# A change to a kernel

A Trainium2 kernel in raw Bass. Each change is traced through the code before it is run; then its result is given, and at the end why.

## The inputs

From the reference program:

~~~python
kernel_name = 'mk_flamingo_gated_d1_seqx_r8_243b42'
~~~

The reference program's inputs, by name, type and shape:

~~~text
x: float32 [8, 128, 512]
ctx_4096: float32 [8, 128, 512]
g_xattn: float32 [1]
g_ffn: float32 [1]
L0_xattn_Wq: float32 [512, 512]
L0_xattn_bq: float32 [512]
L0_xattn_Wk: float32 [512, 128]
L0_xattn_bk: float32 [128]
L0_xattn_Wv: float32 [512, 128]
L0_xattn_bv: float32 [128]
L0_xattn_Wo: float32 [512, 512]
L0_xattn_bo: float32 [512]
L0_ffn_w1: float32 [1792, 512]
L0_ffn_w1_scale: float32 [14, 4]
L0_ffn_w3: float32 [1792, 512]
L0_ffn_w3_scale: float32 [14, 4]
L0_ffn_w2: float32 [512, 1792]
L0_ffn_w2_scale: float32 [4, 14]
~~~

## The kernel

This version passes the check below. Parts that the changes do not touch are left out, as marked.

~~~python
from contextlib import ExitStack
import concourse.bass as bass
from concourse import mybir
F32 = mybir.dt.float32
F32R = mybir.dt.float32r
F16 = mybir.dt.float16
BF16 = mybir.dt.bfloat16
ALU = mybir.AluOpType
ACT = mybir.ActivationFunctionType
AX = mybir.AxisListType
P = 128
NBATCH = 8
DM = 512
KB = DM // P
HEADS = 32
KVH = 8
GJ = HEADS // KVH
DH = DM // HEADS
KVD = KVH * DH
PAIRS = KVH // 2
ROWS = 96
VC = 3 * DH + 1
FF = 1792
NCH = FF // P
HALVES = 2
HT = NBATCH // HALVES
TOK = HT * P
W13 = 2 * KB * P
CW = W13 + DM
NSC = CW // P
CHUNKS = HALVES * NCH
NRAW = 3
NEARLY = 5
NE, NL = 4, 4
EPS = 1e-5
SCALE = DH ** -0.5
KV0, Q0, O0 = 0, KB * 2 * KVD, KB * 2 * KVD + KB * DM
PW = O0 + KB * DM
QH = Q0 + KB * DM // 2
BQ, BK, BO = 0, DM, DM + 2 * KVD
BIAS = BO + DM
GATE, SC = BIAS, BIAS + 2
SMALL = SC + NCH * NSC
def build(nc, x, ctxt, wproj, small, wff, out):
    with ExitStack() as ctx:
        def sb(name, shape, dt=F32):
            return ctx.enter_context(nc.sbuf_tensor(name, shape, dt))
        def sem(name):
            return ctx.enter_context(nc.semaphore(name))
        def need(eng, s, n):
            if isinstance(n, int) and n <= 0:
                return
            eng.wait_ge(s, n)
        def r32(ap):
            return ap.bitcast(F32)
        X = sb("X", [P, NBATCH, DM])
# ... lines 57 to 59 left out
        tg = sb("tg", [P, 2])
        w13H = sb("w13H", [P, 2, W13], F32R)
        w13L = sb("w13L", [P, 2, W13], F32R)
        ps = ctx.enter_context(nc.psum_tensor("ps", [P, 8, 512], F32))
        W0, W1, W2, PVB = (ps[:, 4 + i, :] for i in range(4))
        G = (ps[:, 2, :], W0)
        U = (ps[:, 3, :], W2)
        Y = (ps[:, 0, :], ps[:, 1, :], PVB, W1)
        att = ctx.enter_context(ExitStack())
        def sa(name, shape, dt=F32):
            return att.enter_context(nc.sbuf_tensor(name, shape, dt))
        raw = sa("raw", [P, PW])
        WpH = sa("WpH", [P, PW], F32R)
        WpL = sa("WpL", [P, PW], F32R)
        PH = sa("PH", [P, KVH, GJ * P], F16)
        PL = sa("PL", [P, NL, GJ * P], F16)
        Vp = sa("Vp", [P, NBATCH, KVH, VC + 1], BF16)
        on = sa("on", [P, HEADS, DH])
# ... lines 78 to 90 left out
        xn = sa("xn", [P, DM])
        aTL = sa("aTL", [P, DM], F32R)
        x2n = sa("x2n", [P, DM])
        E = sa("E", [P, NE, GJ * P])
# ... lines 95 to 98 left out
        brow = sa("brow", [P, BIAS], F32R)
        st1, mv1, ve1, rs1 = sa("st1", [P, 6]), sa("mv1", [P, 2]), sa("ve1", [P, 1]), sa("rs1", [P, 1])
        st2, mv2, ve2, rs2 = sa("st2", [P, 6]), sa("mv2", [P, 2]), sa("ve2", [P, 1]), sa("rs2", [P, 1])
        mx = sa("mx", [P, PAIRS, GJ, 2])
        Mtok = sa("Mtok", [P, PAIRS, GJ, 2, 2], F32R)
        vres = sa("vres", [P, KVH, DH])
        rden = sa("rden", [P, HEADS])
        att.close()
        wres = sb("wres", [P, NCH, CW])
        w2H = sb("w2H", [P, 2, DM], F32R)
        w2L = sb("w2L", [P, 2, DM], F32R)
        T = sb("T", [P, 2, TOK])
        A = sb("A", [P, 2, TOK])
# ... lines 112 to 123 left out
        stats1, mean1, ve1_ok, rs1_ok, xn_ok = (sem(n) for n in ("stats1", "mean1", "ve1_ok", "rs1_ok", "xn_ok"))
        stats2, mean2, ve2_ok, rs2_ok, x2n_ok = (sem(n) for n in ("stats2", "mean2", "ve2_ok", "rs2_ok", "x2n_ok"))
# ... lines 126 to 129 left out
        v1_ok, r1_ok, v2_ok, v3_ok = sem("v1_ok"), sem("r1_ok"), sem("v2_ok"), sem("v3_ok")
        kst_ps, kst_ok, qst_ps, qst_ok = sem("kst_ps"), sem("kst_ok"), sem("qst_ps"), sem("qst_ok")
        s_ps, max_ok, mH_ok, mL_ok = sem("s_ps"), sem("max_ok"), sem("mH_ok"), sem("mL_ok")
        mT_ps, mrows = sem("mT_ps"), sem("mrows")
        st_ps, exp_ok, pL_ok = sem("st_ps"), sem("exp_ok"), sem("pL_ok")
        pv_ps, pv_read, on_ok = sem("pv_ps"), sem("pv_read"), sem("on_ok")
        aT_ps, aTH_ok, aTL_ok = sem("aT_ps"), sem("aTH_ok"), sem("aTL_ok")
        o_ps, x2_ok, xcopy_ok = sem("o_ps"), sem("x2_ok"), sem("xcopy_ok")
        x2T_ps, x2H_ok, x2L_ok = sem("x2T_ps"), sem("x2H_ok"), sem("x2L_ok")
        scaled = sem("scaled")
        w13H_ok, w13L_ok, w2H_ok, w2L_ok = sem("w13H_ok"), sem("w13L_ok"), sem("w2H_ok"), sem("w2L_ok")
        g_ps, u_ps, t_ok, a_ok, h_ok, hH_ok, hL_ok = (sem(n) for n in ("g_ps", "u_ps", "t_ok", "a_ok", "h_ok", "hH_ok", "hL_ok"))
        y_used = sem("y_used")
        y_ps, fin_ok, out_done = sem("y_ps"), sem("fin_ok"), sem("out_done")
        block = ctx.enter_context(nc.Block())
        def last(i):
            return isinstance(i, int) and i == NBATCH - 1
        def attention(eng, step):
            for i in (-1, 0):
                step(i, i + 2, i + 1, i if i > -1 else None, None)
            with eng.Fori(1, NBATCH - 2) as i:
                step(i, i + 2, i + 1, i, i - 1)
            for i in (NBATCH - 2, NBATCH - 1):
                step(i, None, i + 1 if i < NBATCH - 1 else None, i, i - 1)
        def feed_forward(eng, ffn):
            for h in range(HALVES):
                c0 = h * NCH
                if h:
                    ffn(h, c0, 0, 0, 1)
                ffn(h, c0 + 1, 1, 1, 2 if h else None)
                with eng.Fori(1, NCH // 2 - 1) as p:
                    ffn(h, c0 + 2 * p, 2 * p, 0, 2 * p + 1)
                    ffn(h, c0 + 2 * p + 1, 2 * p + 1, 1, 2 * p + 2)
                ffn(h, c0 + NCH - 2, NCH - 2, 0, NCH - 1)
                ffn(h, c0 + NCH - 1, NCH - 1, 1, 0 if h < HALVES - 1 else None)
        @block.sync
        def _(sp):
            sp.dma_start(xn[:], x[0]).then_inc(x_in, 16)
            sp.dma_start(raw[:, KV0:Q0], wproj[:, KV0:Q0]).then_inc(wkv_in, 16)
            sp.dma_start(raw[:, Q0:QH], wproj[:, Q0:QH]).then_inc(wq_in, 16)
            sp.dma_start(raw[:, QH:O0], wproj[:, QH:O0]).then_inc(wq2_in, 16)
            sp.dma_start(browf[0:33, :], small[:, 0:BIAS].broadcast_to([33, BIAS])).then_inc(bias_in, 16)
            sp.wait_ge(xT_ps, 1)
            sp.dma_start(xn[:], x[1]).then_inc(x_in, 16)
            sp.dma_start(raw[:, O0:PW], wproj[:, O0:PW]).then_inc(wo_in, 16)
            sp.wait_ge(ctL_ok, 1)
            sp.dma_start(ct[:], ctxt[1]).then_inc(ct_in, 16)
            sp.dma_start(gsc[:], small[:, GATE:SMALL].broadcast_to([P, SMALL - GATE])).then_inc(gsc_in, 16)
            sp.dma_start(X[:], x.rearrange("b p n -> p b n")).then_inc(xres_in, 16)
            with sp.Fori(2, NBATCH) as b:
                sp.wait_ge(ctL_ok, b)
                sp.dma_start(ct[:], ctxt[b]).then_inc(ct_in, 16)
                sp.wait_ge(xT_ps, b)
                sp.dma_start(xn[:], x[b]).then_inc(x_in, 16)
            sp.wait_ge(wpL_ok, 3)
            sp.wait_ge(woL_ok, 1)
# ... lines 186 to 200 left out
        def _(pool):
# ... lines 202 to 217 left out
            pool.memset(unit[:], 1.0).then_inc(consts, 1)
            pool.memset(Vp[:, :, :, 3 * DH:VC], 1.0).then_inc(consts, 1)
            pool.wait_ge(consts, 11)
            pool.wait_ge(ve1_ok, 1)
            pool.tensor_tensor(rs1[:], ve1[:], neghalf[:], ALU.pow).then_inc(rs1_ok, 1)
            pool.wait_ge(ctH_ok, 1)
            pool.tensor_tensor(ctL[:], ct[:], r32(ctH[:]), ALU.subtract).then_inc(ctL_ok, 1)
            def scale(c):
                w = wres[:, c, :].rearrange("p (a n) -> p a n", n=P)
                v = gsc[:, 2 + c * NSC:2 + (c + 1) * NSC].unsqueeze(2).broadcast_to([P, NSC, P])
                pool.wait_ge(wff_in[c], 16)
                pool.tensor_tensor(w, w, v, ALU.mult).then_inc(scaled, 1)
            def step(i, a, f, b, l):
                def low(g):
                    pool.wait_ge(exp_ok, 2 * (8 * b + g + 1))
                    need(pool, pv_ps, 8 * b + g - NL + 1)
                    pool.tensor_tensor(PL[:, g % NL, :], E[:, g % NE, :], PH[:, g, :], ALU.subtract).then_inc(pL_ok, 1)
                if a is not None:
                    pool.wait_ge(ct_in, 16 * (a + 1))
                    need(pool, kv_ps, a)
                    pool.tensor_tensor(ctH[:], ct[:], unit[:].broadcast_to([P, DM]), ALU.mult).then_inc(ctH_ok, 1)
                if isinstance(i, int) and i >= NBATCH - 2:
                    if i == NBATCH - 2:
                        pool.wait_ge(gsc_in, 16)
                    scale(i - NBATCH + 2)
                if b is not None:
                    low(0)
                    low(1)
                if a is not None:
                    need(pool, xn_ok, a)
                    pool.wait_ge(ve1_ok, a + 1)
                    pool.tensor_tensor(rs1[:], ve1[:], neghalf[:], ALU.pow).then_inc(rs1_ok, 1)
                if b is not None:
                    low(2)
                    low(3)
                    low(4)
                if l is not None:
                    need(pool, x2n_ok, l)
                    pool.wait_ge(ve2_ok, l + 1)
                    pool.tensor_tensor(rs2[:], ve2[:], neghalf[:], ALU.pow).then_inc(rs2_ok, 1)
                if b is not None:
                    low(5)
                if a is not None:
                    pool.wait_ge(ctH_ok, a + 1)
                    pool.tensor_tensor(ctL[:], ct[:], r32(ctH[:]), ALU.subtract).then_inc(ctL_ok, 1)
                if isinstance(i, int) and i == -1:
                    pool.wait_ge(wpH_ok, 4)
                    pool.tensor_tensor(WpL[:, O0:PW], raw[:, O0:PW], r32(WpH[:, O0:PW]), ALU.subtract).then_inc(woL_ok, 1)
                if b is not None:
                    low(6)
                    low(7)
            attention(pool, step)
            scale(2)
            pool.wait_ge(ve2_ok, NBATCH)
            pool.wait_ge(x2n_ok, NBATCH - 1)
            pool.tensor_tensor(rs2[:], ve2[:], neghalf[:], ALU.pow).then_inc(rs2_ok, 1)
            for c in range(3, NCH):
                scale(c)
        @block.scalar
        def _(act):
            act.dma_start(ct[:], ctxt[0]).then_inc(ct_in, 16)
            def weights_high(s, c0, c1):
                act.wait_ge(s, 16)
                act.activation(WpH[:, c0:c1], raw[:, c0:c1], ACT.Copy).then_inc(wpH_ok, 1)
            def x_high(a):
                act.wait_ge(xT_ps, a + 1)
                need(act, q_ps, a)
                act.activation(xTH[:], W1, ACT.Copy).then_inc(xTH_ok, 1)
            def k_high(a):
                act.wait_ge(kv_ps, a + 1)
                need(act, ktokL, 2 * a)
                for gg in range(2):
                    act.activation(Ktok[:, :, gg, 0:2, gg, :],
                                   W0[:, 0:KVD].rearrange("p (a g d) -> p a g d", a=PAIRS, g=2)[:, :, gg, :]
                                   .unsqueeze(2).broadcast_to([P, PAIRS, 2, DH]), ACT.Copy).then_inc(ktokH, 1)
            def q_high(a):
                act.wait_ge(q_ps, a + 1)
                need(act, qst_ps, 4 * a)
                need(act, qtokL, a)
                act.activation(Qtok[:, :, 0:3:2, :], W2.rearrange("p (a d) -> p a d", d=32)
                               .unsqueeze(2).broadcast_to([P, PAIRS * GJ, 2, 32]), ACT.Copy).then_inc(qtokH, 1)
            def o_high(l):
                act.wait_ge(aT_ps, l + 1)
                need(act, o_ps, l)
                act.activation(aTH[:], W1, ACT.Copy).then_inc(aTH_ok, 1)
            def x2_high(l):
                act.wait_ge(x2T_ps, l + 1)
                act.activation(x2H[:, :, bass.ds(l * P, P)], W1.rearrange("p (k n) -> p k n", k=KB),
                               ACT.Copy).then_inc(x2H_ok, 1)
            def split13(c, n, s):
                act.wait_ge(scaled, n + 1)
                need(act, u_ps, c - 1)
                act.activation(w13H[:, s, :], wres[:, n, 0:W13], ACT.Copy).then_inc(w13H_ok, 1)
# ... lines 311 to 319 left out
            q_high(0)
            def step(i, a, f, b, l):
                def exps(g):
                    act.wait_ge(st_ps, 8 * b + g + 1)
                    need(act, pL_ok, 8 * b + g - NE + 1)
                    act.activation(E[:, g % NE, :], ps[:, g % 2, :], ACT.Exp, scale=SCALE).then_inc(exp_ok, 1)
                    need(act, pv_ps, 8 * b + g - KVH + 1)
                    act.activation(PH[:, g, :], ps[:, g % 2, :], ACT.Exp, scale=SCALE).then_inc(exp_ok, 1)
                def stack_k(h):
                    act.wait_ge(kst_ps, 4 * f + h + 1)
                    act.activation(Kst[0:ROWS, h, :, :], W0[0:ROWS, 0:2 * P].rearrange("p (g k) -> p g k", g=2),
                                   ACT.Copy).then_inc(kst_ok, 1)
                def stack_q(h):
                    act.wait_ge(qst_ps, 4 * f + h + 1)
                    act.activation(Qst[0:ROWS, h, :], W1[0:ROWS, :], ACT.Copy).then_inc(qst_ok, 1)
                def max_rows(n, h):
                    act.wait_ge(mT_ps, 4 * n + h + 1)
                    act.activation(Qst[ROWS:ROWS + 4, h, :], (W1 if h == 1 else W0)[0:4, :], ACT.Copy).then_inc(mrows, 1)
                if b is not None:
                    max_rows(b, 1)
# ... lines 340 to 384 left out
                if isinstance(i, int) and i == -1:
                    act.wait_ge(gsc_in, 16)
                    act.activation(tg[:], gsc[:, 0:2], ACT.Tanh).then_inc(tanhg, 1)
                if a is not None:
                    k_high(a)
            attention(act, step)
            def tanh(c, s):
                act.wait_ge(g_ps, c + 1)
                need(act, a_ok, c - 1)
                act.activation(T[:, s, :], G[s], ACT.Tanh, scale=0.5).then_inc(t_ok, 1)
            def w2_high(h, c, n, s):
                need(act, y_used, c - 1 - h)
                act.activation(w2H[:, s, :], wres[:, n, W13:CW], ACT.Copy).then_inc(w2H_ok, 1)
            def h_high(c, s):
                act.wait_ge(h_ok, c + 1)
                act.activation(hH[:, s, :], hf[:, s, :], ACT.Copy).then_inc(hH_ok, 1)
            def ffn(h, c, n, s, ahead):
                if ahead is not None:
                    split13(c + 1, ahead, 1 - s)
                tanh(c, s)
                w2_high(h, c, n, s)
                h_high(c, s)
# ... lines 407 to 418 left out
        def _(dve):
            dve.memset(r32(Ktok[:]), 0.0).then_inc(zeros, 1)
            dve.memset(r32(Qst[ROWS:P, 0:2, :]), 0.0).then_inc(zeros, 1)
            def weights_low(n, c0, c1):
                dve.wait_ge(wpH_ok, n)
                dve.tensor_tensor(WpL[:, c0:c1], raw[:, c0:c1], r32(WpH[:, c0:c1]), ALU.subtract).then_inc(wpL_ok, 1)
            def stats(a):
                dve.wait_ge(x_in, 16 * (a + 1))
                dve.bn_stats(st1[:], xn[:]).then_inc(stats1, 1)
                dve.wait_ge(stats1, a + 1)
            def variance(a):
                dve.bn_aggr(mv1[:], st1[:]).then_inc(mean1, 1)
            def epsilon(a):
                dve.wait_ge(mean1, a + 1)
                dve.tensor_scalar(ve1[:], mv1[:, 1:2], EPS, None, ALU.add).then_inc(ve1_ok, 1)
            def normalise(a):
                dve.wait_ge(rs1_ok, a + 1)
                dve.tensor_scalar(xn[:], xn[:], mv1[:, 0:1], rs1[:, 0:1], ALU.subtract, ALU.mult).then_inc(xn_ok, 1)
            def x_low(a):
                dve.wait_ge(xTH_ok, a + 1)
                dve.tensor_tensor(xTL[:], W1, r32(xTH[:]), ALU.subtract).then_inc(xTL_ok, 1)
            def k_low(a):
                dve.wait_ge(ktokH, 2 * a + 2)
                for gg in range(2):
                    dve.tensor_tensor(Ktok[:, :, gg, 2, gg, :],
                                      W0[:, 0:KVD].rearrange("p (a g d) -> p a g d", a=PAIRS, g=2)[:, :, gg, :],
                                      r32(Ktok[:, :, gg, 0, gg, :]), ALU.subtract).then_inc(ktokL, 1)
            def v_first(a):
                dve.tensor_copy(Vp[:, a, :, 0:DH], W0[:, KVD:2 * KVD].rearrange("p (g d) -> p g d", g=KVH)).then_inc(v1_ok, 1)
            def v_rest(a):
                dve.wait_ge(v1_ok, a + 1)
                dve.tensor_tensor(vres[:], W0[:, KVD:2 * KVD].rearrange("p (g d) -> p g d", g=KVH), Vp[:, a, :, 0:DH],
                                  ALU.subtract).then_inc(r1_ok, 1)
            def q_low(a):
                dve.wait_ge(qtokH, a + 1)
                dve.tensor_tensor(Qtok[:, :, 1, :], W2.rearrange("p (a d) -> p a d", d=32),
                                  r32(Qtok[:, :, 0, :]), ALU.subtract).then_inc(qtokL, 1)
            def pv_reduce(b, q):
                dve.wait_ge(pv_ps, 8 * b + 2 * q + 2)
                if q == 0:
                    need(dve, aT_ps, b)
                v = PVB[:, 0:8 * VC].rearrange("p (h c) -> p h c", c=VC)
                dve.tensor_reduce(on[:, 8 * q:8 * q + 8, :], v[:, :, 0:3 * DH].rearrange("p h (t d) -> p h d t", t=3),
                                  AX.X, ALU.add).then_inc(pv_read, 1)
                dve.reciprocal(rden[:, 8 * q:8 * q + 8], v[:, :, 3 * DH]).then_inc(pv_read, 1)
            def pv_norm(b, q):
                o = on[:, 8 * q:8 * q + 8, :]
                dve.wait_ge(pv_read, 2 * (4 * b + q) + 2)
                dve.tensor_tensor(o, o, rden[:, 8 * q:8 * q + 8].unsqueeze(2).broadcast_to([P, 8, DH]),
                                  ALU.mult).then_inc(on_ok, 1)
            def max_reduce(f, h):
                dve.wait_ge(s_ps, 4 * f + h + 1)
                dve.tensor_reduce(mx[:, h, :, :], ps[:, 2:4, :].rearrange("p b (j g k) -> p (b j) g k", j=2, g=2),
                                  AX.X, ALU.max).then_inc(max_ok, 1)
            def max_high(f, h):
                dve.wait_ge(max_ok, 4 * f + h + 1)
                need(dve, mT_ps, 4 * (f - 1) + h + 1)
                dve.tensor_scalar(Mtok[:, h, :, :, 0], mx[:, h, :, :], -1.0, None, ALU.mult).then_inc(mH_ok, 1)
            def max_low(f, h):
                dve.wait_ge(mH_ok, 4 * f + h + 1)
                dve.scalar_tensor_tensor(out=Mtok[:, h, :, :, 1], in0=mx[:, h, :, :], scalar=-1.0,
                                         in1=r32(Mtok[:, h, :, :, 0]), op0=ALU.mult, op1=ALU.subtract).then_inc(mL_ok, 1)
            def attention_low(l):
                dve.wait_ge(aTH_ok, l + 1)
                dve.tensor_tensor(aTL[:], W1, r32(aTH[:]), ALU.subtract).then_inc(aTL_ok, 1)
            def residual(l):
                dve.wait_ge(o_ps, l + 1)
                if isinstance(l, int) and l == 0:
                    dve.wait_ge(xres_in, 16)
                    dve.wait_ge(tanhg, 1)
                need(dve, x2T_ps, l)
                dve.scalar_tensor_tensor(out=x2n[:], in0=W2, scalar=tg[:, 0:1], in1=X[:, l, :],
                                         op0=ALU.mult, op1=ALU.add).then_inc(x2_ok, 1)
            def statistics2(l):
                dve.wait_ge(x2_ok, l + 1)
                dve.bn_stats(st2[:], x2n[:]).then_inc(stats2, 1)
                dve.wait_ge(stats2, l + 1)
            def keep_x2(l):
                dve.tensor_copy(X[:, l, :], x2n[:]).then_inc(xcopy_ok, 1)
            def variance2(l):
                dve.bn_aggr(mv2[:], st2[:]).then_inc(mean2, 1)
            def epsilon2(l):
                dve.wait_ge(mean2, l + 1)
                dve.tensor_scalar(ve2[:], mv2[:, 1:2], EPS, None, ALU.add).then_inc(ve2_ok, 1)
            def normalise2(l):
                dve.wait_ge(rs2_ok, l + 1)
                dve.wait_ge(xcopy_ok, l + 1)
                dve.tensor_scalar(x2n[:], x2n[:], mv2[:, 0:1], rs2[:, 0:1], ALU.subtract, ALU.mult).then_inc(x2n_ok, 1)
            def x2_low(l):
                dve.wait_ge(x2H_ok, l + 1)
                dve.tensor_tensor(x2L[:, :, bass.ds(l * P, P)], W1.rearrange("p (k n) -> p k n", k=KB),
                                  r32(x2H[:, :, bass.ds(l * P, P)]), ALU.subtract).then_inc(x2L_ok, 1)
            def split13(c, n, s):
                dve.wait_ge(w13H_ok, c + 1)
                dve.tensor_tensor(w13L[:, s, :], wres[:, n, 0:W13], r32(w13H[:, s, :]), ALU.subtract).then_inc(w13L_ok, 1)
            dve.wait_ge(consts, 8)
            dve.tensor_copy(identr[:], ident[:]).then_inc(selrows, 1)
            dve.tensor_copy(ones[:], one2[:]).then_inc(selrows, 1)
            stats(0)
            variance(0)
            epsilon(0)
            dve.memset(r32(Qst[ROWS:P, 2:4, :]), 0.0).then_inc(zeros, 1)
            normalise(0)
            weights_low(1, KV0, Q0)
            weights_low(2, Q0, QH)
            x_low(0)
            weights_low(3, QH, O0)
            dve.wait_ge(browH_ok, 1)
            dve.tensor_tensor(brow[32:33, :], browf[32:33, :], r32(brow[32:33, :]), ALU.subtract).then_inc(brow_ok, 1)
            k_low(0)
            v_first(0)
            v_rest(0)
            dve.wait_ge(consts, 11)
            dve.tensor_copy(Kst[ROWS:P, :, :, :], sel[ROWS:P, :, :].unsqueeze(1)
                            .broadcast_to([P - ROWS, PAIRS, 2, P])).then_inc(selrows, 1)
            q_low(0)
            def step(i, a, f, b, l):
# ... lines 536 to 539 left out
                    max_reduce(b, 3)
                if a is not None:
                    stats(a)
                if l is not None:
                    attention_low(l)
                if f is not None:
                    dve.wait_ge(r1_ok, f + 1)
                    dve.tensor_copy(Vp[:, f, :, DH:2 * DH], vres[:]).then_inc(v2_ok, 1)
                if b is not None:
                    max_high(b, 3)
                if a is not None:
                    variance(a)
                    epsilon(a)
                if b is not None:
                    max_low(b, 3)
                if isinstance(i, int) and i == NBATCH - 2:
                    split13(0, 0, 0)
                if a is not None:
                    normalise(a)
                if f is not None:
                    max_reduce(f, 0)
                if b is not None:
                    pv_reduce(b, 0)
                if a is not None:
                    x_low(a)
                if f is not None:
                    dve.wait_ge(v2_ok, f + 1)
                    dve.tensor_tensor(Vp[:, f, :, 2 * DH:3 * DH], vres[:], Vp[:, f, :, DH:2 * DH], ALU.subtract).then_inc(v3_ok, 1)
                if l is not None:
                    residual(l)
                    statistics2(l)
# ... lines 571 to 575 left out
                    max_low(f, 0)
                if l is not None:
                    epsilon2(l)
                    keep_x2(l)
                if b is not None:
                    pv_reduce(b, 1)
                if l is not None:
                    normalise2(l)
                if f is not None:
                    max_reduce(f, 1)
                    max_high(f, 1)
                if b is not None:
                    pv_norm(b, 0)
                if l is not None:
                    x2_low(l)
                if f is not None:
                    max_low(f, 1)
                if b is not None:
                    pv_norm(b, 1)
                    pv_reduce(b, 2)
                if f is not None:
                    max_reduce(f, 2)
                if b is not None:
                    pv_norm(b, 2)
                if a is not None:
                    q_low(a)
                    k_low(a)
                if f is not None:
                    max_high(f, 2)
                if a is not None:
                    v_first(a)
                if f is not None:
                    max_low(f, 2)
                if a is not None:
                    v_rest(a)
            attention(dve, step)
            def final(h):
                for t in range(HT):
                    n = h * HT + t
                    dve.wait_ge(y_ps, n + 1)
                    dve.scalar_tensor_tensor(out=X[:, n, :], in0=Y[t], scalar=tg[:, 1:2], in1=X[:, n, :],
                                             op0=ALU.mult, op1=ALU.add).then_inc(fin_ok, 1)
            def silu(c, s):
                dve.wait_ge(t_ok, c + 1)
                need(dve, h_ok, c - 1)
                dve.scalar_tensor_tensor(out=A[:, s, :], in0=T[:, s, :], scalar=1.0, in1=G[s],
                                         op0=ALU.add, op1=ALU.mult).then_inc(a_ok, 1)
            def gated(c, s):
                dve.wait_ge(u_ps, c + 1)
                dve.wait_ge(a_ok, c + 1)
                need(dve, hL_ok, c - 1)
                dve.scalar_tensor_tensor(out=hf[:, s, :], in0=A[:, s, :], scalar=0.5, in1=U[s],
                                         op0=ALU.mult, op1=ALU.mult).then_inc(h_ok, 1)
            def w2_low(c, n, s):
                dve.wait_ge(w2H_ok, c + 1)
                dve.tensor_tensor(w2L[:, s, :], wres[:, n, W13:CW], r32(w2H[:, s, :]), ALU.subtract).then_inc(w2L_ok, 1)
            def h_low(c, s):
                dve.wait_ge(hH_ok, c + 1)
                dve.tensor_tensor(hL[:, s, :], hf[:, s, :], r32(hH[:, s, :]), ALU.subtract).then_inc(hL_ok, 1)
            def ffn(h, c, n, s, ahead):
                if ahead is not None:
                    split13(c + 1, ahead, 1 - s)
                if isinstance(c, int) and c == NCH:
                    final(0)
                silu(c, s)
                gated(c, s)
                w2_low(c, n, s)
                h_low(c, s)
# ... lines 644 to 650 left out
            w2_low(0, 0, 0)
            residual(l)
            statistics2(l)
            keep_x2(l)
            variance2(l)
            epsilon2(l)
            h_low(0, 0)
            normalise2(l)
            split13(2, 2, 0)
            x2_low(l)
            feed_forward(dve, ffn)
            final(1)
        @block.tensor
        def _(pe):
            def three(out_ap, aH, aL, bH, bL, start, stop):
                pe.matmul(out_ap, aH, bH, start=start, stop=False)
                pe.matmul(out_ap, aH, bL, start=False, stop=False)
                return pe.matmul(out_ap, aL, bH, start=False, stop=stop)
            def turn(out_ap, in_ap):
                if in_ap.dtype == F32R:
                    return pe.matmul(out_ap.bitcast(F32R), in_ap, identr[:], start=True, stop=True, is_transpose=True)
                return pe.matmul(out_ap, in_ap, ident[:], start=True, stop=True, is_transpose=True)
            def turn4(bank, src):
                for k in range(KB):
                    m = turn(bank[:, k * P:(k + 1) * P], src[:, k * P:(k + 1) * P])
                return m
            def project(bank, width, H, L, w0, blocks):
                for k in blocks:
                    c = slice(w0 + k * width, w0 + (k + 1) * width)
                    three(bank[:, 0:width], H[:, k * P:(k + 1) * P], L[:, k * P:(k + 1) * P],
                          WpH[:, c], WpL[:, c], k == 0, False)
            def add_bias(bank, width, b0):
                return pe.matmul(bank[:, 0:width], ones[0:33, :], brow[0:33, b0:b0 + width], start=False, stop=True)
            def g_or_u(c, s, h, which, blocks=range(KB)):
                m0, bank, done = ((0, G[s], g_ps), (KB, U[s], u_ps))[which]
                for k in blocks:
                    w = slice((m0 + k) * P, (m0 + k + 1) * P)
                    t = slice(h * TOK, (h + 1) * TOK)
                    m = three(bank, w13H[:, s, w], w13L[:, s, w], x2H[:, k, t], x2L[:, k, t], k == 0, k == KB - 1)
                if k == KB - 1:
                    m.then_inc(done, 1)
            def values(b, g):
                pe.wait_ge(pL_ok, 8 * b + g + 1)
                if g % 2 == 0:
                    need(pe, pv_read, 2 * (4 * b + g // 2))
                for j in range(GJ):
                    h = (g % 2) * GJ + j
                    o = PVB[:, h * VC:(h + 1) * VC]
                    v = Vp[:, b, g, 0:VC]
                    pe.matmul(o, PH[:, g, j * P:(j + 1) * P], v, start=True, stop=False)
                    m = pe.matmul(o, PL[:, g % NL, j * P:(j + 1) * P], v, start=False, stop=True)
                m.then_inc(pv_ps, 1)
            pe.wait_ge(consts, 11)
            pe.wait_ge(xn_ok, 1)
            turn4(W1, xn).then_inc(xT_ps, 1)
            pe.wait_ge(ctL_ok, 1)
            pe.wait_ge(wpL_ok, 1)
# ... lines 708 to 712 left out
            pe.wait_ge(brow_ok, 1)
            add_bias(W0, 2 * KVD, BK).then_inc(kv_ps, 1)
            pe.wait_ge(wpL_ok, 3)
            project(W2, DM, xTH, xTL, Q0, range(2, KB))
            add_bias(W2, DM, BQ).then_inc(q_ps, 1)
            pe.wait_ge(zeros, 3)
            def step(i, a, f, b, l):
                def scores_t(g):
                    pe.wait_ge(mrows, 4 * b + g // 2 + 1)
                    need(pe, exp_ok, 2 * (8 * b + g - 1))
                    pe.matmul(ps[:, g % 2, :], Kst[:, g // 2, g % 2, :], Qst[:, g // 2, :],
                              start=True, stop=True).then_inc(st_ps, 1)
                def stack_k(h):
                    for gg in range(2):
                        m = turn(W0[0:ROWS, gg * P:(gg + 1) * P],
                                 Ktok[:, h, gg, :, :, :].rearrange("p t g d -> p (t g d)"))
                    m.then_inc(kst_ps, 1)
                def stack_q(h):
                    for j in range(GJ):
                        m = turn(W1[0:ROWS, j * P:(j + 1) * P],
                                 Qtok[:, h * GJ + j, :, :].rearrange("p t d -> p (t d)"))
                    m.then_inc(qst_ps, 1)
                def scores(f, h):
                    pe.wait_ge(kst_ok, 4 * f + h + 1)
                    pe.wait_ge(qst_ok, 4 * f + h + 1)
                    need(pe, max_ok, 4 * f + h)
                    for j in range(GJ):
                        m = pe.matmul(ps[:, 2 + j // 2, (j % 2) * 2 * P:(j % 2 + 1) * 2 * P],
                                      Qst[0:ROWS, h, j * P:(j + 1) * P], Kst[0:ROWS, h, :, :], start=True, stop=True)
                    m.then_inc(s_ps, 1)
                def rows_max(n, h, bank):
                    pe.wait_ge(mL_ok, 4 * n + h + 1)
                    for j in range(GJ):
                        m = turn(bank[0:4, j * P:(j + 1) * P], Mtok[:, h, j, :, :].rearrange("p g t -> p (g t)"))
                    m.then_inc(mT_ps, 1)
# ... lines 748 to 768 left out
                    scores(b, 3)
                if f is not None:
                    pe.wait_ge(ktokL, 2 * f + 2)
                    pe.wait_ge(r1_ok, f + 1)
                    stack_k(0)
                if b is not None:
                    scores_t(2)
                if l is not None:
                    pe.wait_ge(on_ok, 4 * l + 4)
                    if f is not None:
                        pe.wait_ge(qst_ok, 4 * f + 1)
# ... lines 780 to 792 left out
                if b is not None:
                    scores_t(3)
                    pe.wait_ge(v3_ok, b + 1)
                    values(b, 0)
                if f is not None:
# ... lines 798 to 814 left out
                if a is not None:
                    pe.wait_ge(xn_ok, a + 1)
                    if f is not None:
                        pe.wait_ge(qst_ok, 4 * f + 2)
# ... lines 819 to 821 left out
                if l is not None:
                    project(W2, DM, aTH, aTL, O0, range(2, KB))
                    add_bias(W2, DM, BO).then_inc(o_ps, 1)
                if b is not None:
                    if f is not None:
# ... lines 827 to 846 left out
                    scores_t(6)
                if last(i):
                    pe.wait_ge(w13L_ok, 1)
                    pe.wait_ge(max_ok, 4 * NBATCH)
                    g_or_u(0, 0, 0, 0, range(2))
                if a is not None:
                    pe.wait_ge(xTL_ok, a + 1)
                    if l is not None:
                        pe.wait_ge(x2_ok, l + 1)
                    project(W2, DM, xTH, xTL, Q0, range(2))
                if b is not None:
# ... lines 858 to 865 left out
                if l is not None:
                    pe.wait_ge(x2n_ok, l + 1)
                    if f is not None:
                        pe.wait_ge(qst_ok, 4 * f + 3)
                    for k in range(KB):
                        m = turn(W1[:, k * P:(k + 1) * P], x2n[:, k * P:(k + 1) * P])
                    m.then_inc(x2T_ps, 1)
                if a is not None:
                    project(W2, DM, xTH, xTL, Q0, range(2, KB))
                    add_bias(W2, DM, BQ).then_inc(q_ps, 1)
                if b is not None:
                    values(b, 5)
# ... lines 878 to 889 left out
                if a is not None:
# ... lines 891 to 893 left out
                    project(W0, 2 * KVD, ctH, ctL, KV0, range(2))
                    project(W0, 2 * KVD, ctH, ctL, KV0, range(2, KB))
                    add_bias(W0, 2 * KVD, BK).then_inc(kv_ps, 1)
            attention(pe, step)
            def gu(c, s, h):
                pe.wait_ge(w13L_ok, c + 1)
                need(pe, h_ok, c - 1)
                g_or_u(c, s, h, 0)
                g_or_u(c, s, h, 1)
            def y(c, s, start, stop):
                pe.wait_ge(hL_ok, c + 1)
                pe.wait_ge(w2L_ok, c + 1)
                for t in range(HT):
                    w = slice(t * P, (t + 1) * P)
                    m = three(Y[t], hH[:, s, w], hL[:, s, w], w2H[:, s, :], w2L[:, s, :], start, stop)
                    if stop:
                        m.then_inc(y_ps, 1)
                if not stop:
                    m.then_inc(y_used, 1)
# ... lines 913 to 915 left out
            g_or_u(0, 0, 0, 1, range(2, KB))
            pe.wait_ge(on_ok, 4 * NBATCH)
            pe.wait_ge(x2L_ok, l)
            turn4(W1, on[:].rearrange("p h d -> p (h d)")).then_inc(aT_ps, 1)
            pe.wait_ge(w13L_ok, 2)
            pe.wait_ge(mrows, 4 * NBATCH)
            g_or_u(1, 1, 0, 0, range(2))
            pe.wait_ge(aTL_ok, NBATCH)
            pe.wait_ge(x2_ok, l)
            project(W2, DM, aTH, aTL, O0, range(KB))
            add_bias(W2, DM, BO).then_inc(o_ps, 1)
            g_or_u(1, 1, 0, 0, range(2, KB))
            pe.wait_ge(x2_ok, NBATCH)
            g_or_u(1, 1, 0, 1)
            pe.wait_ge(x2n_ok, NBATCH)
            turn4(W1, x2n).then_inc(x2T_ps, 1)
            gu(2, 0, 0)
            pe.wait_ge(exp_ok, 2 * KVH * NBATCH)
            pe.wait_ge(x2L_ok, NBATCH)
            y(0, 0, True, False)
# ... lines 936 to 952 left out
def kernel(**inputs):
# ... lines 954 to 958 left out
    def rows(w):
        return w.reshape(KB, P, w.shape[1]).transpose(1, 0, 2).reshape(P, -1)
    def pairs(w):
        return w.reshape(-1, PAIRS, 2, GJ, DH).transpose(0, 1, 3, 2, 4).reshape(-1, DM)
# ... lines 963 to 973 left out
    args = [nc.dram_tensor("in_" + k, v.shape, F32, kind="ExternalInput").ap() for k, v in arrays.items()]
    out = nc.dram_tensor("out", arrays["x"].shape, F32, kind="ExternalOutput").ap()
# ... lines 976 to 979 left out
~~~

## The check

Each version is built for the chip and then run in the instruction-level simulator with its race detector on. The run must end, and the outputs must be finite and agree with the reference within bounds. A version can fail by a data race, a semaphore race, a deadlock, NaN or inf, wrong values, a read of memory that it has not written, or a refusal by the build. The simulator fills memory that was never written with NaN and refuses most reads of bytes that still belong to an earlier tile. The race detector takes semaphore waits and drains, with what follows from them, as order. Queue order serves between TensorE's matmuls and transposes, except in the row-tile case below; on another engine it does not order a compute instruction's write after an earlier compute instruction's read, whatever the distance. It also counts as data races, when nothing orders them, two engines on one PSUM bank and 32-partition quadrant, reads included; two matmuls from different row tiles of one tiling mode into one bank and quadrant; and two Pool instructions in which different Q7 cores both read or both write the same 16 partitions, the cores being counted from each operand's start partition. A wait on an engine's compute instruction covers its earlier compute instructions. Most reads of SBUF or PSUM bytes last written under another tensor's name are refused, padding included.

## Change 1, to the kernel above

~~~diff
--- before.py
+++ after.py
@@ -65,6 +65,9 @@
         G = (ps[:, 2, :], W0)
         U = (ps[:, 3, :], W2)
         Y = (ps[:, 0, :], ps[:, 1, :], PVB, W1)
+        PVO = PVB[:, 0:8 * VC].rearrange("p (h c) -> p h c", c=VC)
+        MX = PVB[:, 8 * VC:8 * VC + PAIRS * GJ * 2].rearrange("p (h j g) -> p h j g", h=PAIRS, j=GJ)
+        VW = W0[:, KVD:2 * KVD].rearrange("p (g d) -> p g d", g=KVH)
         att = ctx.enter_context(ExitStack())
         def sa(name, shape, dt=F32):
             return att.enter_context(nc.sbuf_tensor(name, shape, dt))
@@ -99,9 +102,7 @@
         brow = sa("brow", [P, BIAS], F32R)
         st1, mv1, ve1, rs1 = sa("st1", [P, 6]), sa("mv1", [P, 2]), sa("ve1", [P, 1]), sa("rs1", [P, 1])
         st2, mv2, ve2, rs2 = sa("st2", [P, 6]), sa("mv2", [P, 2]), sa("ve2", [P, 1]), sa("rs2", [P, 1])
-        mx = sa("mx", [P, PAIRS, GJ, 2])
         Mtok = sa("Mtok", [P, PAIRS, GJ, 2, 2], F32R)
-        vres = sa("vres", [P, KVH, DH])
         rden = sa("rden", [P, HEADS])
         att.close()
         wres = sb("wres", [P, NCH, CW])
@@ -134,7 +135,7 @@
         st_ps, exp_ok, pL_ok = sem("st_ps"), sem("exp_ok"), sem("pL_ok")
         pv_ps, pv_read, on_ok = sem("pv_ps"), sem("pv_read"), sem("on_ok")
         aT_ps, aTH_ok, aTL_ok = sem("aT_ps"), sem("aTH_ok"), sem("aTL_ok")
-        o_ps, x2_ok, xcopy_ok = sem("o_ps"), sem("x2_ok"), sem("xcopy_ok")
+        o_ps, x2_ok = sem("o_ps"), sem("x2_ok")
         x2T_ps, x2H_ok, x2L_ok = sem("x2T_ps"), sem("x2H_ok"), sem("x2L_ok")
         scaled = sem("scaled")
         w13H_ok, w13L_ok, w2H_ok, w2L_ok = sem("w13H_ok"), sem("w13L_ok"), sem("w2H_ok"), sem("w2L_ok")
@@ -144,13 +145,11 @@
         block = ctx.enter_context(nc.Block())
         def last(i):
             return isinstance(i, int) and i == NBATCH - 1
-        def attention(eng, step):
-            for i in (-1, 0):
-                step(i, i + 2, i + 1, i if i > -1 else None, None)
-            with eng.Fori(1, NBATCH - 2) as i:
-                step(i, i + 2, i + 1, i, i - 1)
-            for i in (NBATCH - 2, NBATCH - 1):
-                step(i, None, i + 1 if i < NBATCH - 1 else None, i, i - 1)
+        def attention(step):
+            def batch(n):
+                return n if 0 <= n < NBATCH else None
+            for i in range(-1, NBATCH):
+                step(i, batch(i + 2), batch(i + 1), batch(i), batch(i - 1))
         def feed_forward(eng, ffn):
             for h in range(HALVES):
                 c0 = h * NCH
@@ -220,6 +219,14 @@
             pool.wait_ge(consts, 11)
             pool.wait_ge(ve1_ok, 1)
             pool.tensor_tensor(rs1[:], ve1[:], neghalf[:], ALU.pow).then_inc(rs1_ok, 1)
+            def normalise(a):
+                pool.wait_ge(rs1_ok, a + 1)
+                pool.tensor_scalar(xn[:], xn[:], mv1[:, 0:1], rs1[:, 0:1], ALU.subtract, ALU.mult).then_inc(xn_ok, 1)
+            def normalise2(l):
+                pool.wait_ge(rs2_ok, l + 1)
+                need(pool, x2T_ps, l)
+                pool.tensor_scalar(x2n[:], X[:, l, :], mv2[:, 0:1], rs2[:, 0:1], ALU.subtract, ALU.mult).then_inc(x2n_ok, 1)
+            normalise(0)
             pool.wait_ge(ctH_ok, 1)
             pool.tensor_tensor(ctL[:], ct[:], r32(ctH[:]), ALU.subtract).then_inc(ctL_ok, 1)
             def scale(c):
@@ -247,6 +254,7 @@
                     need(pool, xn_ok, a)
                     pool.wait_ge(ve1_ok, a + 1)
                     pool.tensor_tensor(rs1[:], ve1[:], neghalf[:], ALU.pow).then_inc(rs1_ok, 1)
+                    normalise(a)
                 if b is not None:
                     low(2)
                     low(3)
@@ -255,6 +263,7 @@
                     need(pool, x2n_ok, l)
                     pool.wait_ge(ve2_ok, l + 1)
                     pool.tensor_tensor(rs2[:], ve2[:], neghalf[:], ALU.pow).then_inc(rs2_ok, 1)
+                    normalise2(l)
                 if b is not None:
                     low(5)
                 if a is not None:
@@ -266,11 +275,12 @@
                 if b is not None:
                     low(6)
                     low(7)
-            attention(pool, step)
+            attention(step)
             scale(2)
             pool.wait_ge(ve2_ok, NBATCH)
             pool.wait_ge(x2n_ok, NBATCH - 1)
             pool.tensor_tensor(rs2[:], ve2[:], neghalf[:], ALU.pow).then_inc(rs2_ok, 1)
+            normalise2(NBATCH - 1)
             for c in range(3, NCH):
                 scale(c)
         @block.scalar
@@ -387,7 +397,7 @@
                     act.activation(tg[:], gsc[:, 0:2], ACT.Tanh).then_inc(tanhg, 1)
                 if a is not None:
                     k_high(a)
-            attention(act, step)
+            attention(step)
             def tanh(c, s):
                 act.wait_ge(g_ps, c + 1)
                 need(act, a_ok, c - 1)
@@ -431,9 +441,6 @@
             def epsilon(a):
                 dve.wait_ge(mean1, a + 1)
                 dve.tensor_scalar(ve1[:], mv1[:, 1:2], EPS, None, ALU.add).then_inc(ve1_ok, 1)
-            def normalise(a):
-                dve.wait_ge(rs1_ok, a + 1)
-                dve.tensor_scalar(xn[:], xn[:], mv1[:, 0:1], rs1[:, 0:1], ALU.subtract, ALU.mult).then_inc(xn_ok, 1)
             def x_low(a):
                 dve.wait_ge(xTH_ok, a + 1)
                 dve.tensor_tensor(xTL[:], W1, r32(xTH[:]), ALU.subtract).then_inc(xTL_ok, 1)
@@ -444,39 +451,41 @@
                                       W0[:, 0:KVD].rearrange("p (a g d) -> p a g d", a=PAIRS, g=2)[:, :, gg, :],
                                       r32(Ktok[:, :, gg, 0, gg, :]), ALU.subtract).then_inc(ktokL, 1)
             def v_first(a):
-                dve.tensor_copy(Vp[:, a, :, 0:DH], W0[:, KVD:2 * KVD].rearrange("p (g d) -> p g d", g=KVH)).then_inc(v1_ok, 1)
+                dve.tensor_copy(Vp[:, a, :, 0:DH], VW).then_inc(v1_ok, 1)
             def v_rest(a):
                 dve.wait_ge(v1_ok, a + 1)
-                dve.tensor_tensor(vres[:], W0[:, KVD:2 * KVD].rearrange("p (g d) -> p g d", g=KVH), Vp[:, a, :, 0:DH],
-                                  ALU.subtract).then_inc(r1_ok, 1)
+                dve.tensor_tensor(VW, VW, Vp[:, a, :, 0:DH], ALU.subtract).then_inc(r1_ok, 1)
+                dve.wait_ge(r1_ok, a + 1)
+                dve.tensor_copy(Vp[:, a, :, DH:2 * DH], VW).then_inc(v2_ok, 1)
+            def v_last(a):
+                dve.wait_ge(v2_ok, a + 1)
+                dve.tensor_tensor(Vp[:, a, :, 2 * DH:3 * DH], VW, Vp[:, a, :, DH:2 * DH], ALU.subtract).then_inc(v3_ok, 1)
             def q_low(a):
                 dve.wait_ge(qtokH, a + 1)
                 dve.tensor_tensor(Qtok[:, :, 1, :], W2.rearrange("p (a d) -> p a d", d=32),
                                   r32(Qtok[:, :, 0, :]), ALU.subtract).then_inc(qtokL, 1)
             def pv_reduce(b, q):
                 dve.wait_ge(pv_ps, 8 * b + 2 * q + 2)
+                dve.reciprocal(rden[:, 8 * q:8 * q + 8], PVO[:, :, 3 * DH]).then_inc(pv_read, 1)
+                dve.tensor_reduce(PVO[:, :, 0:DH], PVO[:, :, 0:3 * DH].rearrange("p h (t d) -> p h d t", t=3),
+                                  AX.X, ALU.add).then_inc(pv_read, 1)
+            def pv_norm(b, q):
+                dve.wait_ge(pv_read, 2 * (4 * b + q) + 2)
                 if q == 0:
                     need(dve, aT_ps, b)
-                v = PVB[:, 0:8 * VC].rearrange("p (h c) -> p h c", c=VC)
-                dve.tensor_reduce(on[:, 8 * q:8 * q + 8, :], v[:, :, 0:3 * DH].rearrange("p h (t d) -> p h d t", t=3),
-                                  AX.X, ALU.add).then_inc(pv_read, 1)
-                dve.reciprocal(rden[:, 8 * q:8 * q + 8], v[:, :, 3 * DH]).then_inc(pv_read, 1)
-            def pv_norm(b, q):
-                o = on[:, 8 * q:8 * q + 8, :]
-                dve.wait_ge(pv_read, 2 * (4 * b + q) + 2)
-                dve.tensor_tensor(o, o, rden[:, 8 * q:8 * q + 8].unsqueeze(2).broadcast_to([P, 8, DH]),
+                dve.tensor_tensor(on[:, 8 * q:8 * q + 8, :], PVO[:, :, 0:DH], rden[:, 8 * q:8 * q + 8].unsqueeze(2).broadcast_to([P, 8, DH]),
                                   ALU.mult).then_inc(on_ok, 1)
             def max_reduce(f, h):
                 dve.wait_ge(s_ps, 4 * f + h + 1)
-                dve.tensor_reduce(mx[:, h, :, :], ps[:, 2:4, :].rearrange("p b (j g k) -> p (b j) g k", j=2, g=2),
+                dve.tensor_reduce(MX[:, h, :, :], ps[:, 2:4, :].rearrange("p b (j g k) -> p (b j) g k", j=2, g=2),
                                   AX.X, ALU.max).then_inc(max_ok, 1)
             def max_high(f, h):
                 dve.wait_ge(max_ok, 4 * f + h + 1)
                 need(dve, mT_ps, 4 * (f - 1) + h + 1)
-                dve.tensor_scalar(Mtok[:, h, :, :, 0], mx[:, h, :, :], -1.0, None, ALU.mult).then_inc(mH_ok, 1)
+                dve.tensor_scalar(Mtok[:, h, :, :, 0], MX[:, h, :, :], -1.0, None, ALU.mult).then_inc(mH_ok, 1)
             def max_low(f, h):
                 dve.wait_ge(mH_ok, 4 * f + h + 1)
-                dve.scalar_tensor_tensor(out=Mtok[:, h, :, :, 1], in0=mx[:, h, :, :], scalar=-1.0,
+                dve.scalar_tensor_tensor(out=Mtok[:, h, :, :, 1], in0=MX[:, h, :, :], scalar=-1.0,
                                          in1=r32(Mtok[:, h, :, :, 0]), op0=ALU.mult, op1=ALU.subtract).then_inc(mL_ok, 1)
             def attention_low(l):
                 dve.wait_ge(aTH_ok, l + 1)
@@ -486,24 +495,17 @@
                 if isinstance(l, int) and l == 0:
                     dve.wait_ge(xres_in, 16)
                     dve.wait_ge(tanhg, 1)
-                need(dve, x2T_ps, l)
-                dve.scalar_tensor_tensor(out=x2n[:], in0=W2, scalar=tg[:, 0:1], in1=X[:, l, :],
+                dve.scalar_tensor_tensor(out=X[:, l, :], in0=W2, scalar=tg[:, 0:1], in1=X[:, l, :],
                                          op0=ALU.mult, op1=ALU.add).then_inc(x2_ok, 1)
             def statistics2(l):
                 dve.wait_ge(x2_ok, l + 1)
-                dve.bn_stats(st2[:], x2n[:]).then_inc(stats2, 1)
+                dve.bn_stats(st2[:], X[:, l, :]).then_inc(stats2, 1)
                 dve.wait_ge(stats2, l + 1)
-            def keep_x2(l):
-                dve.tensor_copy(X[:, l, :], x2n[:]).then_inc(xcopy_ok, 1)
             def variance2(l):
                 dve.bn_aggr(mv2[:], st2[:]).then_inc(mean2, 1)
             def epsilon2(l):
                 dve.wait_ge(mean2, l + 1)
                 dve.tensor_scalar(ve2[:], mv2[:, 1:2], EPS, None, ALU.add).then_inc(ve2_ok, 1)
-            def normalise2(l):
-                dve.wait_ge(rs2_ok, l + 1)
-                dve.wait_ge(xcopy_ok, l + 1)
-                dve.tensor_scalar(x2n[:], x2n[:], mv2[:, 0:1], rs2[:, 0:1], ALU.subtract, ALU.mult).then_inc(x2n_ok, 1)
             def x2_low(l):
                 dve.wait_ge(x2H_ok, l + 1)
                 dve.tensor_tensor(x2L[:, :, bass.ds(l * P, P)], W1.rearrange("p (k n) -> p k n", k=KB),
@@ -518,7 +520,6 @@
             variance(0)
             epsilon(0)
             dve.memset(r32(Qst[ROWS:P, 2:4, :]), 0.0).then_inc(zeros, 1)
-            normalise(0)
             weights_low(1, KV0, Q0)
             weights_low(2, Q0, QH)
             x_low(0)
@@ -528,6 +529,7 @@
             k_low(0)
             v_first(0)
             v_rest(0)
+            v_last(0)
             dve.wait_ge(consts, 11)
             dve.tensor_copy(Kst[ROWS:P, :, :, :], sel[ROWS:P, :, :].unsqueeze(1)
                             .broadcast_to([P - ROWS, PAIRS, 2, P])).then_inc(selrows, 1)
@@ -542,9 +544,6 @@
                     stats(a)
                 if l is not None:
                     attention_low(l)
-                if f is not None:
-                    dve.wait_ge(r1_ok, f + 1)
-                    dve.tensor_copy(Vp[:, f, :, DH:2 * DH], vres[:]).then_inc(v2_ok, 1)
                 if b is not None:
                     max_high(b, 3)
                 if a is not None:
@@ -554,17 +553,13 @@
                     max_low(b, 3)
                 if isinstance(i, int) and i == NBATCH - 2:
                     split13(0, 0, 0)
-                if a is not None:
-                    normalise(a)
                 if f is not None:
                     max_reduce(f, 0)
                 if b is not None:
                     pv_reduce(b, 0)
+                    pv_norm(b, 0)
                 if a is not None:
                     x_low(a)
-                if f is not None:
-                    dve.wait_ge(v2_ok, f + 1)
-                    dve.tensor_tensor(Vp[:, f, :, 2 * DH:3 * DH], vres[:], Vp[:, f, :, DH:2 * DH], ALU.subtract).then_inc(v3_ok, 1)
                 if l is not None:
                     residual(l)
                     statistics2(l)
@@ -576,27 +571,21 @@
                     max_low(f, 0)
                 if l is not None:
                     epsilon2(l)
-                    keep_x2(l)
                 if b is not None:
                     pv_reduce(b, 1)
-                if l is not None:
-                    normalise2(l)
+                    pv_norm(b, 1)
                 if f is not None:
                     max_reduce(f, 1)
                     max_high(f, 1)
-                if b is not None:
-                    pv_norm(b, 0)
                 if l is not None:
                     x2_low(l)
                 if f is not None:
                     max_low(f, 1)
                 if b is not None:
-                    pv_norm(b, 1)
                     pv_reduce(b, 2)
+                    pv_norm(b, 2)
                 if f is not None:
                     max_reduce(f, 2)
-                if b is not None:
-                    pv_norm(b, 2)
                 if a is not None:
                     q_low(a)
                     k_low(a)
@@ -608,7 +597,8 @@
                     max_low(f, 2)
                 if a is not None:
                     v_rest(a)
-            attention(dve, step)
+                    v_last(a)
+            attention(step)
             def final(h):
                 for t in range(HT):
                     n = h * HT + t
@@ -651,11 +641,9 @@
             w2_low(0, 0, 0)
             residual(l)
             statistics2(l)
-            keep_x2(l)
             variance2(l)
             epsilon2(l)
             h_low(0, 0)
-            normalise2(l)
             split13(2, 2, 0)
             x2_low(l)
             feed_forward(dve, ffn)
@@ -692,7 +680,7 @@
             def values(b, g):
                 pe.wait_ge(pL_ok, 8 * b + g + 1)
                 if g % 2 == 0:
-                    need(pe, pv_read, 2 * (4 * b + g // 2))
+                    need(pe, on_ok, 4 * b + g // 2)
                 for j in range(GJ):
                     h = (g % 2) * GJ + j
                     o = PVB[:, h * VC:(h + 1) * VC]
@@ -769,7 +757,7 @@
                     scores(b, 3)
                 if f is not None:
                     pe.wait_ge(ktokL, 2 * f + 2)
-                    pe.wait_ge(r1_ok, f + 1)
+                    pe.wait_ge(v3_ok, f + 1)
                     stack_k(0)
                 if b is not None:
                     scores_t(2)
@@ -894,7 +882,7 @@
                     project(W0, 2 * KVD, ctH, ctL, KV0, range(2))
                     project(W0, 2 * KVD, ctH, ctL, KV0, range(2, KB))
                     add_bias(W0, 2 * KVD, BK).then_inc(kv_ps, 1)
-            attention(pe, step)
+            attention(step)
             def gu(c, s, h):
                 pe.wait_ge(w13L_ok, c + 1)
                 need(pe, h_ok, c - 1)
~~~

### Trace

1. The hunks, in order.
- Views added: `PVO` is bank 7 columns 0:8*VC, `MX` is bank 7 after it, and `VW` is bank 4 (`W0`) columns KVD:2*KVD.
- SBUF tensors `mx` and `vres` and the semaphore `xcopy_ok` go.
- `attention` becomes a plain Python loop over i = -1..7.
- Pool takes over `normalise` (xn, mv1, rs1) and `normalise2` (X, x2n, mv2, rs2).
- DVE: `v_rest` works in place in `VW`, and `v_last` follows it. `pv_reduce` works in place in `PVO`. `pv_norm` reads `PVO` and writes `on`. The max functions use `MX`. `residual` writes X, and `keep_x2` goes.
- DVE step order: `pv_norm(b, q)` moves to just behind `pv_reduce(b, q)`, and the V copies move to the end of the step.
- PE: `values` waits `on_ok` instead of `pv_read`, and `stack_k(0)` waits `v3_ok` instead of `r1_ok`.

2. Space. VC = 3*16+1 = 49, so 8*VC = 392. `MX` has 4*4*2 = 32 columns, 392:424, inside the 512 fp32 of a bank. `VW` is columns 128:256 of bank 4. SBUF shrinks.

3. `attention` trips. i=-1 gives (a,f,b,l) = (1,0,None,None), and i=0 gives (2,1,0,None). i=3 gives (5,4,3,2), i=6 gives (None,7,6,5), and i=7 gives (None,None,7,6). These match the old tuples; only the loop is unrolled.

4. Operand legality. The Trainium skill's PSUM page allows a VectorE instruction one tensor input from PSUM. `tensor_tensor(VW, VW, Vp[...])` has one, `pv_norm` takes `PVO` plus SBUF `rden`, and `max_low` takes `MX` plus SBUF `Mtok`. Writes to PSUM are fp32. Pool touches only xn, X, x2n, mv and rs, all SBUF. No refusal arises here.

5. Does Pool's `normalise(a)` race on mv1 or xn? It waits `rs1_ok` a+1. That increment follows `ve1_ok` a+1, which follows `bn_aggr`. The next `bn_aggr` into mv1 follows `stats(a+1)`, which waits `x_in`; that DMA waits `xT_ps`, and the PE turn waits `xn_ok`. The chain closes for a=0 and for a=2 alike.

6. Does `normalise2(l)` race? X[:, l, :] was written before `x2_ok`, then `stats2`, `mean2` and `ve2_ok` l+1. x2n is overwritten only after `x2T_ps` l. mv2 is next written by `variance2(l+1)`, and `x2_low(l)` comes before that on DVE; it waits `x2H_ok`, reached through `x2T_ps` and `x2n_ok`. Ordered.

7. Does `VW` in W0 survive until `v_last`? `v_first(a)` follows `k_low(a)`, which waits `ktokH` 2a+2, so ACT has finished reading bank 4. `v1_ok`, `r1_ok` and `v2_ok` order the in-place chain. PE's next printed write to W0, `stack_k(0)`, waits `v3_ok` f+1. `values(b, 0)` also waits `v3_ok` b+1, so it sees all three thirds of Vp. Closed by those waits.

8. In-place `pv_reduce`: `rden` is read from column 48 first, and the reduce writes columns 0:16 of each head. Output d lands on the first element of its own sum, and later d values do not read it. `pv_norm` waits `pv_read` 2*(4b+q)+2, which covers both. For the next pair PE waits `on_ok` 4b+q, which counts `pv_norm(b, q-1)`. For b=3, q=1 that is 13, right for 12 earlier plus one. The `PVO` columns are protected.

9. Is bank 7 as a whole protected? `MX` shares the bank with `PVB`, and all 128 partitions are used. `values` writes bank 7 from PE; `max_reduce` writes it and `max_high` and `max_low` read it from DVE. The Trainium skill's PSUM page puts the collision at bank and quadrant, whatever the columns, and the check counts it as a race. Before, only the pv operations shared the bank with PE. So every MX access now needs an order against every `values`.

10. Which waits give that order? In `values`, only even g waits for DVE: `need(pe, on_ok, 4 * b + g // 2)`. For g=4 this releases PE after `pv_norm(b, 1)`. In DVE order after `pv_norm(b, 1)` come `max_reduce(f, 1)`, `max_high(f, 1)`, `x2_low(l)`, `max_low(f, 1)`, and only then `pv_reduce(b, 2)`, which waits `pv_ps` 8b+6. All three MX accesses thus fall between the release of values(b,4) and the wait that joins values(b,5).

11. Middle trip i=3 (b=3, f=4, l=2). DVE's `x2_low(2)` waits `x2H_ok` 3, hence `x2T_ps` 3. On PE the x2T turn is followed, all printed, by `project(W2, ... range(2, KB))`, `add_bias` and `values(b, 5)`. `values(3, 5)` waits only `pL_ok` 30. Can that wait imply `max_low(4, 1)`? `low(5)` follows exps and earlier pv work. A PE wait on `mL_ok` 18 ahead of x2T would deadlock, since `max_low(4, 1)` sits behind `x2_low(2)`. Nothing printed between x2T and values(3,5) waits for DVE, so `max_low(4, 1)` is not ordered before that write.

12. Can `max_low(4, 1)` be ordered after values(3,5) instead? Its only PE-side conditions are `x2T_ps` 3, which precedes that matmul, and `s_ps` 18 through `max_reduce(4, 1)`. The place of `scores(f, 1)` is left out (partly left out: step). `stack_q(1)` and `stack_q(2)` both stand before the x2T turn by the waits on `qst_ok` 4f+2 and 4f+3. Only if `scores(f, 1)` stood behind `values(b, 5)` would this one pair close.

13. Other pairs need similar luck. `max_low(b, 3)` follows `stats(a)`, which waits an x DMA. `values(b, 0)` waits `v3_ok` b+1, now signalled a step earlier, plus `pL_ok` and `on_ok` 4b; none of these covers `max_low(b, 3)`. After `pv_norm(b, 0)`, PE is free to start values(b,2), while `max_low(f, 0)` is still ahead of `pv_reduce(b, 1)`. After `pv_norm(b, 2)`, values(b,6) is free while `max_reduce(f, 2)` writes `MX`. No wait was added for any of them.

14. Do the data survive? `start=True` clears has_written bits, not data, so MX values are not lost that way. The fault is the bank sharing alone.

15. Forecast. The V chain, the Pool normalisation and the in-place pv reduction close on their semaphores. `MX` in the bank that PE fills through `values` has no matching order, apart from possible help by left-out positions. The expected first failure is a bank 7 conflict between DVE's max operations and PE's `values`, reported as a data race, probably in step i=0 or soon after.

Verdict before the run: it fails with a data race (chance of passing: 9 in 100).

### Result

The version failed with a data race.

~~~text
PsumBankConflict: PSUM bank conflict (core 0): DVE READ(ps) and the earlier PE WRITE(ps) both use PSUM bank 7, partitions 0-31, and nothing orders them: the earlier instruction is PE instruction #128 and engine DVE is only synchronized with PE instructions through #114.
Prior Instruction I-2449 :  PE Matmult out=[dt.float32@ps_set+3584:[[4096, 128], [1, 49]]] in=[dt.bfloat16@Vp_set:[[3200, 128], [1, 49]], dt.float16@PL_set:[[2048, 128], [1, 128]]] start_tensor_calc=False stop_tensor_calc=True tile_size=(128, 128) tile_position=(0, 0) 
Current Instruction I-1421 : DVE TensorScalarPtr wait:S[max_ok]>=4 out=[dt.float32r@Mtok_set+48:[[64, 128], [2, 8]]] in=[dt.float32@ps_set+4000:[[4096, 128], [1, 8]], -1] op0=AluOpType.mult reverse0=False op1=AluOpType.bypass reverse1=False apply_transpose=False is_tensor_scalar_addr=False is_scalar_tensor_tensor=False is_tensor_tensor_scan=False negate_second_output=False  update:S[mH_ok]++1
~~~

## Trying a fix

Steps 9 and 13 found this: `ps+4000` is 3584+392+24, so `MX` with h=3, read by `max_high(0, 3)`. PE #128 is `values(0, 0)`; DVE knows PE only through #114. A repair must take all max results out of PE's bank; SBUF does that without new waits.

~~~diff
--- before.py
+++ after.py
@@ -67,5 +67,4 @@
         Y = (ps[:, 0, :], ps[:, 1, :], PVB, W1)
         PVO = PVB[:, 0:8 * VC].rearrange("p (h c) -> p h c", c=VC)
-        MX = PVB[:, 8 * VC:8 * VC + PAIRS * GJ * 2].rearrange("p (h j g) -> p h j g", h=PAIRS, j=GJ)
         VW = W0[:, KVD:2 * KVD].rearrange("p (g d) -> p g d", g=KVH)
         att = ctx.enter_context(ExitStack())
@@ -103,4 +102,5 @@
         st1, mv1, ve1, rs1 = sa("st1", [P, 6]), sa("mv1", [P, 2]), sa("ve1", [P, 1]), sa("rs1", [P, 1])
         st2, mv2, ve2, rs2 = sa("st2", [P, 6]), sa("mv2", [P, 2]), sa("ve2", [P, 1]), sa("rs2", [P, 1])
+        MX = sa("MX", [P, PAIRS, GJ, 2])
         Mtok = sa("Mtok", [P, PAIRS, GJ, 2, 2], F32R)
         rden = sa("rden", [P, HEADS])
~~~

All max operations then leave bank 7; there `PVO` remains, guarded by `pv_ps` and `on_ok`. `MX` takes 128 bytes per partition, less than the 512 that `vres` freed, so space holds. The remaining risk is a fault hidden behind the first: `VW` in bank 4 against a left-out write to `W0`, or `rden`, which now lies 512 bytes lower. The printed waits speak against the former, so a pass is likely. Chance of passing: 82 in 100.

The patched version stopped with an error in the simulator.

~~~text
RuntimeError: an output partially overlaps an input of the same instruction, and the engine reads and writes as it goes rather than reading the whole input first, so it would read bytes it has already written. Use disjoint tensors, an exact alias, or a layout whose writes trail its reads.
~~~

### A second try, on top of the first

The run no longer reports the bank 7 conflict; the first fault hid another, which now shows. The message names no instruction. By the code it is `tensor_reduce` in `pv_reduce`: it reads columns 0:48 of each head of `PVO` and writes 0:16 of them, a partial overlap. The other in-place forms that the change adds, `VW` in `v_rest` and X in `residual`, are exact aliases. Step 8 argued that later sums skip written elements, but the simulator refuses the layout. A repair needs a disjoint output. Bank 7 has 512-392 = 120 free columns, fewer than the 8*16 = 128 needed, so `on` in SBUF receives the sums. The `aT_ps` wait then moves ahead of the reduction, and `pv_norm` scales `on` as an exact alias.

~~~diff
--- before.py
+++ after.py
@@ -468,11 +468,12 @@
                 dve.wait_ge(pv_ps, 8 * b + 2 * q + 2)
                 dve.reciprocal(rden[:, 8 * q:8 * q + 8], PVO[:, :, 3 * DH]).then_inc(pv_read, 1)
-                dve.tensor_reduce(PVO[:, :, 0:DH], PVO[:, :, 0:3 * DH].rearrange("p h (t d) -> p h d t", t=3),
+                if q == 0:
+                    need(dve, aT_ps, b)
+                dve.tensor_reduce(on[:, 8 * q:8 * q + 8, :], PVO[:, :, 0:3 * DH].rearrange("p h (t d) -> p h d t", t=3),
                                   AX.X, ALU.add).then_inc(pv_read, 1)
             def pv_norm(b, q):
+                o = on[:, 8 * q:8 * q + 8, :]
                 dve.wait_ge(pv_read, 2 * (4 * b + q) + 2)
-                if q == 0:
-                    need(dve, aT_ps, b)
-                dve.tensor_tensor(on[:, 8 * q:8 * q + 8, :], PVO[:, :, 0:DH], rden[:, 8 * q:8 * q + 8].unsqueeze(2).broadcast_to([P, 8, DH]),
+                dve.tensor_tensor(o, o, rden[:, 8 * q:8 * q + 8].unsqueeze(2).broadcast_to([P, 8, DH]),
                                   ALU.mult).then_inc(on_ok, 1)
             def max_reduce(f, h):
~~~

The reduction then reads PSUM and writes SBUF, so no partial overlap is left there. The `aT_ps` wait moves up by one instruction, with no new cycle, and guards the first write to `on`. `pv_read` still rises by two per pair, and `on_ok` still releases PE after both reads of `PVO`. What remains is a later hidden fault, such as a left-out write to `W0` beside `VW`, or the shifted `rden`; a pass is likely. Chance of passing: 83 in 100.

The patched version passed the check.

The passing run confirms both patches together; no chip ran the version. The patch cures both faults and gives up `MX` in PSUM and the in-place `PVO` reduction. `need(pe, on_ok, 4 * b + g // 2)` now orders more than needed: `pv_norm` no longer reads `PVO`, so `pv_read` would serve. "A repair must take all max results out" is too strong: ordering each access would also serve. "A repair needs a disjoint output" is too strong as well: the message also allows a layout whose writes trail its reads.

## Why change 1 failed

The first rule comes from the check: two engines on one PSUM bank and quadrant race unless ordered, whatever the columns. Before the change `mx` lay in SBUF, where no bank rule applied.

The second comes from the simulator: for the VectorE instructions here, an output may exactly alias an input, but a partial overlap is refused unless the simulator finds that its writes trail its reads. Before, `on` received the sums.

By the Trainium skill's PSUM page, if two such accesses meet in time the chip raises `PSUM_COLLISION`, and colliding reads mostly return wrong data; not run here. For the second, by the element order of step 8 no later sum reads a written element, so it is not shown that a chip would give wrong sums; there the patch meets the simulator's rule.

The trace in hindsight. Step 9 decided the first fault, and step 13 came to the reported place, naming `max_low(b, 3)` where the message has `max_high(b, 3)`, two accesses of the same slot.

The second fault was missed. Step 4's "No refusal arises here" is false, and step 15 lets the in-place reduction close on semaphores, which cannot cure an overlap inside one instruction. Step 8 argued from element order alone.

Other false words: step 9, "only the pv operations shared the bank with PE"; `Y` also holds `PVB`, which `final` reads. Step 4, "Pool touches only xn, X, x2n, mv and rs"; `low` also touches E, PH and PL, all SBUF. Step 12, "Its only PE-side conditions"; `max_high(4, 1)`, ahead of `max_low(4, 1)`, also waits `mT_ps` 14. PE's `scores_t(2)` needs that count through `mrows` 14 before `values(3, 0)`, so the conclusion of the step stands.

Steps 7 and 12 lean on left-out lines. The patched version keeps `VW` and the Pool normalisation, so the doubt of step 7 closes for the simulator; where `scores(f, 1)` stands in step 12 stays unknown. With `MX` in SBUF the further bank 7 pairs of steps 10 to 13 are gone.

To carry over. When a change moves scratch into a PSUM bank that another engine reads or writes, check every access to the scratch against every access of that engine to the bank on the same 32-partition quadrant, since disjoint columns do not separate them. Look for an order, by waits or drains and what follows from them, for each pair, not just the pairs that share data. When it also makes a VectorE instruction like those here work in place, check that the output is an exact alias of the input or disjoint from it, or that the simulator accepts the layout as one whose writes trail its reads.
